# A change to a kernel

A Trainium2 kernel in raw Bass. Each change is traced through the code before it is run; then its result is given, and at the end why.

## The inputs

From the reference program:

~~~python
kernel_name = 'mk_prb_d2_jaxref_r8_c2f5c0'
~~~

The reference program's inputs, by name, type and shape:

~~~text
L0_attn_x: float32 [4, 512, 256]
L0_attn_wq: float32 [256, 256]
L0_attn_bq: float32 [256]
L0_attn_wk: float32 [256, 256]
L0_attn_bk: float32 [256]
L0_attn_wv: float32 [256, 256]
L0_attn_bv: float32 [256]
L0_attn_wo: float32 [256, 256]
L0_attn_bo: float32 [256]
L0_ffn_router_weight: float32 [32, 256]
L0_ffn_e_bias: float32 [32]
L0_ffn_Wg: float32 [32, 176, 256]
L0_ffn_Wu: float32 [32, 176, 256]
L0_ffn_Wd: float32 [32, 256, 176]
L0_ffn_sWg: float32 [352, 256]
L0_ffn_sWu: float32 [352, 256]
L0_ffn_sWd: float32 [256, 352]
L1_attn_Wq: float32 [16, 256]
L1_attn_Wk: float32 [16, 256]
L1_attn_Wog: float32 [256, 256]
L1_attn_Wig: float32 [256, 256]
L1_attn_g_weight: float32 [256]
L1_ffn_gate_weight: float32 [8, 256]
L1_ffn_gate_w: float32 [8, 176, 256]
L1_ffn_up_w: float32 [8, 176, 256]
L1_ffn_down_w: float32 [8, 256, 176]
L1_ffn_sh_gate_w: float32 [352, 256]
L1_ffn_sh_up_w: float32 [352, 256]
L1_ffn_sh_down_w: float32 [256, 352]
~~~

## The kernel

This version passes the check below. Parts that the changes do not touch are left out, as marked.

~~~python
from contextlib import ExitStack
import numpy as np
import concourse.bass as bass
from concourse import mybir
F32 = mybir.dt.float32
F32R = mybir.dt.float32r
I32 = mybir.dt.int32
U32 = mybir.dt.uint32
ALU = mybir.AluOpType
ACT = mybir.ActivationFunctionType
AX_X = mybir.AxisListType.X
P = 128
D = 256
KD = D // P
BATCH, SEQ = 4, 512
T = BATCH * SEQ
BLK = 512
NBLK = T // BLK
NT = T // P
HT = NT // 2
HEAD = 16
NH = P // HEAD
LN_EPS = 1e-5
TINY = 1e-8
E0, G0, F0 = 32, 8, 176
TOPG0, TOPK0, SCALE0 = 4, 8, 2.5
E1, G1, F1 = 8, 4, 176
TOPG1, TOPK1 = 2, 2
SHARED = 2 * F0
SC = 3
FH = F0 // 2
PAIRS = HT * P * TOPK0
NB = PAIRS // P + E0 - 1
SLOTS = NB * P
XB_RING, WD_RING, YB_RING, YK_RING = 4, 3, 3, 6
FILL_ROWS = 5
FILLS = SLOTS // (P * FILL_ROWS)
SCATTERS = HT * TOPK0
FILL_DEPTH, SCATTER_DEPTH = 2, 4
W_EARLY = 13
W_CHUNKS = ((0, W_EARLY), (W_EARLY, 19), (19, 26), (26, E0))
EXPERT_BYTES = KD * 2 * F0 * 4
NB1 = HT * TOPK1 + E1 - 1
SLOTS1 = NB1 * P
SCATTERS1 = HT * TOPK1
CH = 32
NCH = SEQ // CH
GLA_SCALE = float(HEAD) ** -0.5
QUARTERS = 4
C_ID, C_HEADS, C_CAUSAL, C_NEGL, C_START = 0, P, 2 * P, 3 * P, 4 * P
C_TRI = C_START + SEQ
C_EPS = C_TRI + G1 * G1
C_HSEL = C_EPS + 1
C_THR = C_HSEL + NH
C_PIDX = C_THR + HT
C_ALL = C_PIDX + 1
V_BQ, V_GW, V_ROUTE0 = 0, 2, 4
V_ROUTE1 = V_ROUTE0 + KD * E0
V_ALL = V_ROUTE1 + KD * E1
R_BKV, R_BO, R_EB = 0, 2 * D, 3 * D
R_ALL = R_EB + E0
KVW = P + 2
SW = P + NH
STD_AT, WIDTH_AT, LOGITS_AT, ROUTE_AT = 0, 2, 6, 7
PLACE_AT = ROUTE_AT + 6
TABLE_AT = PLACE_AT + 2
KQ_AT, DECAY_AT, CHUNKS_AT = 0, 2, 8
MEAN_AT = CHUNKS_AT + NCH
OUT_AT = MEAN_AT + NBLK + 1
LAST_STEP = OUT_AT + 4 * NBLK
class Block:
    def __init__(self, layer, half, b, routed):
        self.layer, self.half, self.b, self.routed = layer, half, b, routed
        self.tile, self.part = HT * half + b // 2, b % 2
# ... lines 75 to 82 stand in the diff
    _k.g, _k.n, _k.before, _k.added = _g, len(ROUTED), len(ROUTED), _added
    if _k.routed:
        ROUTED.append(_k)
    elif _k.part == 1:
        _added += 1
ALL_BLOCKS = len(BLOCKS)
# ... lines 89 to 102 stand in the diff
EXPERT_ROW_AT = (12, 14)
def needed(n):
    return n > 0
def build(nc, x_nat, w_attn, sh_gu, sh_dn, wgu0, wdn0, wgu1, wdn1, sh_gu1, sh_dn1, vecs, rows, consts, w_gla, out):
    with ExitStack() as ctx:
        def sem(name):
            return ctx.enter_context(nc.semaphore(name))
        def f(ap):
            return ap.bitcast(F32)
        banks = ctx.enter_context(nc.psum_tensor("banks", [P, 8, BLK], F32))
        bank = [banks[:, i, :] for i in range(8)]
        def region(start, limit):
            cursor = [start]
            def at(name, shape, dt=F32):
                size = 4
                for n in shape[1:]:
# ... lines 119 to 129 left out
        HI_AT = W_AT + E0 * EXPERT_BYTES
# ... lines 131 to 136 left out
        acc = main("acc", [P, NT, D])
        tok = main("tok", [P, NT, D])
        wgu = main("wgu", [P, E0, KD, 2 * F0])
# ... lines 140 to 145 left out
        bn = small("bn", [P, NT, 6])
        mean_var = small("mean_var", [P, NT, 2])
        rstd = small("rstd", [P, NT])
        slot_idx = small("slot_idx", [P, NT, TOPK0], U32)
        wk = small("wk", [P, NT, TOPK0])
        table = small("table", [1, 2, 96], I32)
        table1 = small("table1", [1, 2, 32], I32)
        score1 = small("score1", [P, NT, E1])
        pick1 = small("pick1", [P, NT, E1])
        rep1 = small("rep1", [P, NT, E1])
        group1 = small("group1", [P, NT, G1])
        rank1 = small("rank1", [P, NT, 8])
        top1 = small("top1", [P, NT, 8])
        tot1 = small("tot1", [P, NT, 1])
# ... lines 160 to 170 left out
        top_slot1 = small("top_slot1", [P, NT, 8])
        slot_idx1 = small("slot_idx1", [P, NT, TOPK1], U32)
        wk1_eq = small("wk1_eq", [P, HT, TOPK1, E1])
        wk1 = small("wk1", [P, NT, TOPK1])
        rms = small("rms", [P, NT])
# ... lines 176 to 184 left out
        early = region(W_AT + W_EARLY * EXPERT_BYTES, SP_AT)
# ... lines 186 to 196 left out
        wk_eq = early("wk_eq", [P, HT, TOPK0, E0])
        score = early("score", [P, NT, E0])
        pick = early("pick", [P, NT, E0])
        rep = early("rep", [P, NT, E0])
        group = early("group", [P, NT, G0])
        rank = early("rank", [P, NT, G0])
        top = early("top", [P, NT, 8])
        tot = early("tot", [P, NT, 1])
        mask = early("mask", [P, 2, E0, HT])
        upto = early("upto", [P, E0, HT])
        slot = early("slot", [P, 2, HT, E0])
        n_blocks = early("n_blocks", [P, 2, E0])
        ends = early("ends", [P, 2, E0])
        bases = early("bases", [P, 2, E0])
        is_end = early("is_end", [P, 2, E0])
        e_col = early("e_col", [P, 2, 1])
        top_slot = early("top_slot", [P, NT, TOPK0])
# ... lines 214 to 218 left out
        over = beside("over", [P, E0, HT])
        reset = beside("reset", [P, E0, HT])
# ... lines 221 to 223 left out
        kq = late("kq", [P, KD, 2, BATCH, P])
        q_bd = late("q_bd", [P, NCH, BATCH, CH])
        k_bd = late("k_bd", [P, NCH, BATCH, CH])
        e_bd = late("e_bd", [P, NCH, BATCH, CH])
# ... lines 228 to 230 left out
        x_chunk = late("x_chunk", [P, 2, KD, BATCH, CH])
# ... lines 232 to 252 left out
        w_in = [sem(f"w_in{c}") for c in range(len(W_CHUNKS))]
# ... lines 254 to 277 left out
        slots_done = sem("slots_done")
        expert_done = sem("expert_done")
        table_mm = sem("table_mm")
        table_done = sem("table_done")
        wk_done = sem("wk_done")
# ... lines 283 to 288 left out
        sh_dn_mm = sem("sh_dn_mm")
# ... lines 290 to 307 left out
        attn_added = sem("attn_added")
        x_tp = sem("x_tp")
        xt_done = sem("xt_done")
        gu_mm = sem("gu_mm")
# ... lines 312 to 361 left out
        block = ctx.enter_context(nc.Block())
        def blk(c):
            return slice(c * BLK, (c + 1) * BLK)
        def of_ring(n, s, size):
            return len(range(s, n, size))
        def whole(ap):
            return ap.rearrange("p a n -> p (a n)")
        @block.sync
        def _(sp):
            def tokens_in(c):
                sp.dma_start(acc[:, 4 * c:4 * c + 4, :], x_nat[blk(c), :].rearrange("(j p) d -> p j d", p=P))\
                    .then_inc(x_in[c], 16)
            def fill(h):
                rows_ = xg[h].rearrange("(n p r) d -> n p (r d)", p=P, r=FILL_ROWS)
                for n in range(FILLS * h, FILLS * (h + 1)):
                    s = n % FILL_DEPTH
                    if n >= FILL_DEPTH:
                        sp.wait_ge(fill_in[s], 16 * (n // FILL_DEPTH))
                    sp.dma_start(rows_[n - FILLS * h], zeros[:]).then_inc(fill_in[s], 16)
            def experts_in(c):
                first, last = W_CHUNKS[c]
                sp.dma_start(wgu[:, first:last], wgu0[:, first:last]).then_inc(w_in[c], 16)
            tokens_in(0)
            sp.dma_start(cst[:], consts).then_inc(const_in, 16)
            tokens_in(1)
            sp.dma_start(vec[:], vecs).then_inc(rows_in, 16)
            sp.dma_start(row[:], rows.partition_broadcast(P)).then_inc(rows_in, 16)
            sp.dma_start(shw[:], sh_gu).then_inc(shared_in, 16)
            tokens_in(2)
            tokens_in(3)
            sp.dma_start(shd[:], sh_dn).then_inc(shared_in, 16)
            sp.wait_ge(zeros_made, 1)
            fill(0)
            sp.dma_start(w0[:], w_attn).then_inc(w0_in, 16)
            experts_in(0)
            fill(1)
            for h in range(2):
                for first in range(0, NB1, FILL_ROWS):
                    r = min(FILL_ROWS, NB1 - first)
                    sp.dma_start(xg1[h][first * P:(first + r) * P, :].rearrange("(p r) d -> p (r d)", r=r),
                                 zeros[:, 0:r * D]).then_inc(fill1_in, 16)
            sp.wait_ge(attn_added, NT)
            sp.wait_ge(wk_done, 2)
            sp.wait_ge(table_done, 2)
            def block_rows(k):
                x, y = (xg, xg1)[k.layer], k.n % XB_RING
                if k.b == 0 and k.layer == 0:
                    for s in range(SCATTER_DEPTH):
                        sp.wait_ge(scat_in[s], 16 * of_ring(SCATTERS * (k.half + 1), s, SCATTER_DEPTH))
                elif k.b == 0:
                    sp.wait_ge(scat1_in[k.half], 16 * SCATTERS1)
                if k.n >= XB_RING:
                    sp.wait_ge(x_tp, k.n - XB_RING + 1)
                sp.dma_start(xb[:, y, :], x[k.half][k.b * P:(k.b + 1) * P, :]).then_inc(xb_in[y], 16)
            def down_weights(k):
                s = k.n % WD_RING
                src = (wdn0, wdn1)[k.layer]
                if k.layer == 0:
                    e = sp.value_load(table[0:1, k.half, k.b:k.b + 1], min_val=0, max_val=E0 - 1)
                else:
                    if k.b == 0:
                        sp.wait_ge(table1_done, k.half + 1)
                    e = sp.value_load(table1[0:1, k.half, k.b:k.b + 1], min_val=0, max_val=E1 - 1)
                if k.n >= WD_RING:
                    sp.wait_ge(d_mm, ROUTED[k.n - WD_RING].g + 1)
                sp.dma_start(wd[:, s].rearrange("p a n -> p (a n)"),
                             src[bass.ds(e, 1), :, :].rearrange("a p n -> p (a n)")).then_inc(wd_in[s], 16)
            def block_out(k):
                y = (yg, yg1)[k.layer][k.half]
                sp.wait_ge(y_done, k.n + 1)
                sp.dma_start(y[k.b * P:(k.b + 1) * P, :], yb[:, k.n % YB_RING, :]).then_inc(y_st[k.n % YB_RING], 16)
            for k in BLOCKS[0:4]:
                block_rows(k)
            for k in BLOCKS[0:2]:
                down_weights(k)
            experts_in(1)
            for g in range(ALL_BLOCKS + 1):
                if g >= 1 and BLOCKS[g - 1].routed:
                    block_out(BLOCKS[g - 1])
                if g + 2 < ALL_BLOCKS and BLOCKS[g + 2].routed:
                    down_weights(BLOCKS[g + 2])
                if g + 4 < ALL_BLOCKS and BLOCKS[g + 4].routed:
                    block_rows(BLOCKS[g + 4])
                if g in (4, 10):
                    experts_in(2 + (4, 10).index(g))
                if g == 16:
                    sp.dma_start(shw1[:], sh_gu1).then_inc(shared1_in, 16)
                    sp.dma_start(shd1[:], sh_dn1).then_inc(shared1_in, 16)
                    sp.dma_start(w1_raw[:], w_gla).then_inc(gla_in, 16)
                if g in (NB + 68, NB + 74):
                    e = E1 // 2 * (NB + 68, NB + 74).index(g)
                    sp.wait_ge(gu_mm, NB + 64)
                    sp.dma_start(wgu_1[:, e:e + E1 // 2], wgu1[:, e:e + E1 // 2]).then_inc(wgu1_in, 16)
            for c in range(NBLK):
                sp.wait_ge(y_turned, 2 * c + 2)
                sp.wait_ge(combined, GATHERS if c >= 2 else GATHERS - SCATTERS1)
                sp.dma_start(out[blk(c), :].rearrange("(j p) d -> p j d", p=P), acc[:, 4 * c:4 * c + 4, :])\
                    .then_inc(stored, 16)
            sp.wait_ge(stored, 16 * NBLK)
        @block.gpsimd
        def _(pool):
            v = nc.gpsimd
            v.memset(zeros[:], 0.0).then_inc(zeros_made, 1)
            v.memset(mean_w[:], 1.0 / D)
# ... lines 466 to 480 left out
            def rows_out(h):
                pool.wait_ge(slots_done, h + 1)
                for s in range(FILL_DEPTH):
                    pool.wait_ge(fill_in[s], 16 * of_ring(FILLS * (h + 1), s, FILL_DEPTH))
                for i in range(SCATTERS):
# ... lines 486 to 490 left out
                    if h == 1:
                        pool.wait_ge(gu_mm, 1 + i)
                    elif i < SCATTERS // 2:
                        pool.wait_ge(sh_dn_mm, 5 + i // 3)
                    else:
                        pool.wait_ge(kv_mm, 1 + (i - SCATTERS // 2) // 2)
                    pool.indirect_dma_start(xg[h], bass.IndirectOffsetOnAxis(ap=slot_idx[:, t, k:k + 1], axis=0),
                                            tok[:, t, :], None).then_inc(scat_in[s], 16)
            def outputs_in(layer, h):
                per, y = (TOPK0, TOPK1)[layer], (yg, yg1)[layer][h]
                idx = (slot_idx, slot_idx1)[layer]
                done = NB * (h + 1) if layer == 0 else LAYER0_BLOCKS + NB1 * (h + 1)
                for s in range(YB_RING):
                    pool.wait_ge(y_st[s], 16 * of_ring(done, s, YB_RING))
                for i in range(HT * per):
                    n = HT * per * h + i + 2 * SCATTERS * layer
                    t, k = HT * h + i // per, i % per
                    if n >= YK_RING:
                        pool.wait_ge(combined, n - YK_RING + 1)
                    pool.indirect_dma_start(yk[:, n % YK_RING, :], None, y,
                                            bass.IndirectOffsetOnAxis(ap=idx[:, t, k:k + 1], axis=0))\
                        .then_inc(yk_in[n % YK_RING], 16)
            def rows_out1(h):
                pool.wait_ge(slots1_done, h + 1)
# ... lines 515 to 520 stand in the diff
            rows_out(1)
            outputs_in(0, 0)
            rows_out1(0)
            outputs_in(0, 1)
            pool.wait_ge(gu_mm, LAYER0_BLOCKS)
            pool.wait_ge(gla_in, 16)
            for z in (q_bd, k_bd, e_bd):
                v.memset(z[:], 0.0)
            v.memset(s_st[:, 0, :], 0.0).then_inc(bd_clear, 1)
            v.memset(kq[:], 0.0).then_inc(pool_chain, 1)
            pool.wait_ge(pool_chain, 3)
            raw = w1_raw[:, :, 0:2 * HEAD].rearrange("p k (w h) -> p k w h", w=2)
            for b in range(BATCH):
                v.tensor_copy(kq[:, :, :, b, 32 * b:32 * b + HEAD], raw).then_inc(kq_made, 1)
            rows_out1(1)
            outputs_in(1, 0)
            outputs_in(1, 1)
        @block.tensor
        def _(pe):
# ... lines 540 to 549 left out
            def logits0(h):
                pe.wait_ge(rows_in, 32)
                pe.wait_ge(normed, 4 * h + 4)
                for t in range(HT):
                    for k in range(KD):
                        mm = pe.matmul(bank[7][:, t * E0:(t + 1) * E0],
                                       xn[:, k, (HT * h + t) * P:(HT * h + t + 1) * P],
                                       vec[:, V_ROUTE0 + k * E0:V_ROUTE0 + (k + 1) * E0], start=k == 0, stop=k == 1)
                mm.then_inc(logits_done, 1)
            def slot_sums(h):
# ... lines 560 to 562 left out
                if h:
                    pe.wait_ge(slots_done, h)
# ... lines 565 to 569 left out
                pe.matmul(bank[7][:, D:D + E0], ones[:], upto[:, :, HT - 1],
                          start=True, stop=True, skip_group_check=True).then_inc(slot_mm, 1)
            def expert_row(h):
                pe.wait_ge(expert_done, h + 1)
                pe.matmul(bank[7][0:1, 3 * P:3 * P + NB], e_col[:, h, :], cst[:, C_ID:C_ID + NB],
# ... lines 575 to 591 left out
            def shared_turn(t):
# ... lines 593 to 595 left out
                for c, at in enumerate((0, P, SHARED - P)):
                    mm = pe.transpose(bank[4][:, c * P:(c + 1) * P], sh_h[:, t % 2, at:at + P], eye)
                mm.then_inc(sh_tp, 1)
            def shared_down(t):
# ... lines 600 to 605 left out
                mm.then_inc(sh_dn_mm, 1)
# ... lines 607 to 613 left out
            for t in range(NT):
                if t + 1 < NT:
                    shared_gate(t + 1)
                shared_turn(t)
                if t + 1 < NT:
# ... lines 619 to 626 left out
                if t in SLOT_SUMS_AT:
                    slot_sums(SLOT_SUMS_AT.index(t))
                if t in EXPERT_ROW_AT:
                    expert_row(EXPERT_ROW_AT.index(t))
            def kv_product(t):
                b, j = divmod(t, 4)
                if t == 0:
                    pe.wait_ge(w0_in, 16)
                    pe.wait_ge(sh_hid, NT)
                if t >= 2:
                    pe.wait_ge(kv_biased, t - 1)
                if b >= 2 and j < 2:
                    pe.wait_ge(attn_added, 4 * (b - 2) + 3 + j)
                for k in range(KD):
                    mm = pe.matmul(bank[j % 2][:], xn[:, k, t * P:(t + 1) * P], w0[:, k, D:3 * D],
                                   start=k == 0, stop=k == 1)
                mm.then_inc(kv_mm, 1)
# ... lines 644 to 659 left out
            def ratio_product(t):
# ... lines 661 to 665 left out
                else:
                    pe.wait_ge(sh_added, NT)
# ... lines 668 to 671 left out
            def attn_turn(b, k):
# ... lines 673 to 675 left out
                elif k == 0:
                    pe.wait_ge(table_done, 2)
# ... lines 678 to 680 left out
            def out_product(t):
                b, j = divmod(t, 4)
                pe.wait_ge(attn_turned, 2 * b + 2)
                if j < 2:
                    pe.wait_ge(kv_biased, min(4 * b + 8, NT))
                if t >= 2:
                    pe.wait_ge(attn_added, t - 1)
                for k in range(KD):
                    mm = pe.matmul(bank[j % 2][:, 0:D], at_[:, k, j * P:(j + 1) * P], w0[:, k, 3 * D:4 * D],
                                   start=k == 0, stop=k == 1)
                mm.then_inc(projected, 1)
# ... lines 692 to 697 left out
                mm.then_inc(x_tp, 1)
            expert = [None, None]
            def block_expert(k):
                if k.layer == 0:
                    expert[k.g % 2] = pe.value_load(table[0:1, k.half, k.b:k.b + 1], min_val=0, max_val=E0 - 1)
                elif k.routed:
                    if k.b == 0:
                        pe.wait_ge(table1_done, k.half + 1)
                    expert[k.g % 2] = pe.value_load(table1[0:1, k.half, k.b:k.b + 1], min_val=0, max_val=E1 - 1)
            def block_up(k, c):
                if c == 0:
                    if k.g >= 2:
                        pe.wait_ge(hid_done, k.g - 1)
                    if k.routed:
                        pe.wait_ge(xt_done, k.n + 1)
                if k.layer == 0:
                    if c == 0:
                        for part, (first, _) in enumerate(W_CHUNKS):
                            if k.g == first:
                                pe.wait_ge(w_in[part], 16)
                    rows_ = xt[:, k.n % 2, c, :]
                    weights = wgu[:, bass.ds(expert[k.g % 2], 1), c, :].rearrange("p a n -> p (a n)")
                elif k.routed:
                    if c == 0 and k.b == 0:
                        pe.wait_ge(wgu1_in, 32)
                    rows_ = xt[:, k.n % 2, c, :]
                    weights = wgu_1[:, bass.ds(expert[k.g % 2], 1), c, :].rearrange("p a n -> p (a n)")
                else:
                    if c == 0 and k.b == 0:
                        pe.wait_ge(shared1_in, 32)
                        pe.wait_ge(normed1, QUARTERS * (k.half + 1))
                    rows_ = xn[:, c, k.tile * P:(k.tile + 1) * P]
                    weights = shw1[:, k.part, c, :]
                mm = pe.matmul(bank[2 + k.g % 2][:, 0:2 * F0], rows_, weights,
                               start=c == 0, stop=c == 1, skip_group_check=True)
                if c == 1:
                    mm.then_inc(gu_mm, 1)
            def block_hidden_turn(k):
                pe.wait_ge(hid_done, k.g + 1)
                if k.g >= 1:
                    pe.wait_ge(ht_done, k.g)
                for c in range(2):
                    mm = pe.transpose(bank[6][0:FH, c * P:(c + 1) * P], hb_[:, k.g % 2, c * FH:(c + 1) * FH], eye)
                mm.then_inc(ht_tp, 1)
            def block_down(k):
                pe.wait_ge(ht_done, k.g + 1)
                start = k.routed or k.part == 0
                if k.routed:
                    pe.wait_ge(wd_in[k.n % WD_RING], 16 * (k.n // WD_RING + 1))
                if start and k.before:
                    pe.wait_ge(y_done, k.before)
                if start and k.added:
                    pe.wait_ge(sh1_added, k.added)
                for c in range(2):
                    weights = wd[:, k.n % WD_RING, c, :] if k.routed else shd1[:, k.part, c, :]
                    mm = pe.matmul(bank[7][:, 0:D], ht[:, k.g % 2, c, :], weights, start=start and c == 0,
                                   stop=c == 1 and (k.routed or k.part == 1), skip_group_check=True)
                mm.then_inc(d_mm, 1)
            for b in range(BATCH + 1):
                for j in range(4):
                    if b < BATCH:
                        kv_product(4 * b + j)
                    if b >= 1:
                        ratio_product(4 * (b - 1) + j)
                if b < BATCH:
                    query_product(b, 0)
                    query_product(b, 1)
                if b >= 1:
                    attn_turn(b - 1, 0)
                    attn_turn(b - 1, 1)
                    for j in range(4):
                        out_product(4 * (b - 1) + j)
                if b < BATCH:
                    state_product(b, 0)
                    state_product(b, 1)
            side = bank[5]
            def prepare(h, n, end):
                if end == 1:
                    return
                if WIDTH_AT <= n < LOGITS_AT:
                    q = n - WIDTH_AT
                    u = QUARTERS * h + q
                    pe.wait_ge(nat1_normed, u + 1)
                    if u:
                        pe.wait_ge(normed1, u)
                    if h and q == 0:
                        pe.wait_ge(table1_done, 1)
                    for k in range(KD):
                        for j in range(2):
                            mm = pe.transpose(side[:, (2 * k + j) * P:(2 * k + j + 1) * P],
                                              tok[:, HT * h + 2 * q + j, k * P:(k + 1) * P], eye)
                    mm.then_inc(width1_tp, 1)
                elif n == LOGITS_AT:
                    pe.wait_ge(normed1, QUARTERS * (h + 1))
# ... lines 792 to 798 left out
                elif n == PLACE_AT:
# ... lines 800 to 806 left out
                elif n == TABLE_AT:
                    pe.wait_ge(expert1_done, h + 1)
                    pe.matmul(side[0:1, 2 * P:2 * P + NB1], e_col1[:, h, :], cst[:, C_ID:C_ID + NB1],
                              start=True, stop=True, skip_group_check=True).then_inc(table1_mm, 1)
            def recurrence_product(w):
                pe.wait_ge(normed1, 2 * QUARTERS)
                pe.wait_ge(kq_made, BATCH)
                for b in range(BATCH):
# ... lines 815 to 878 left out
            def recur(n, end):
# ... lines 880 to 888 left out
                elif OUT_AT <= n < LAST_STEP:
                    c, part = divmod(n - OUT_AT, 4)
                    if part < 2:
                        gate_product(c, part)
                    else:
                        output_turn(c, part - 2)
            def steps(g, end):
                for h in range(2):
                    prepare(h, g - PREP_AT[h], end)
                recur(g - RECUR_AT, end)
            block_turn(BLOCKS[0])
            block_turn(BLOCKS[1])
            block_expert(BLOCKS[0])
            block_expert(BLOCKS[1])
            block_up(BLOCKS[0], 0)
            block_up(BLOCKS[0], 1)
            for g in range(END_AT):
                nxt = BLOCKS[g + 1] if g + 1 < ALL_BLOCKS else None
                if nxt:
                    block_up(nxt, 0)
                if g < ALL_BLOCKS:
                    block_hidden_turn(BLOCKS[g])
                if nxt:
                    block_up(nxt, 1)
                if g + 2 < ALL_BLOCKS:
                    block_expert(BLOCKS[g + 2])
                if g + 2 < ALL_BLOCKS and BLOCKS[g + 2].routed:
                    block_turn(BLOCKS[g + 2])
                steps(g, 0)
                if g < ALL_BLOCKS:
                    block_down(BLOCKS[g])
                steps(g, 1)
        @block.scalar
        def _(act):
# ... lines 923 to 932 left out
            def scores(h):
                act.wait_ge(logits_done, h + 1)
                v.activation(score[:, HT * h:HT * h + HT].rearrange("p t e -> p (t e)"), bank[7][:, 0:HT * E0],
# ... lines 936 to 941 left out
            def shared_turned(t):
                act.wait_ge(sh_tp, t + 1)
                if t >= 2:
                    act.wait_ge(sh_dn_mm, t - 1)
# ... lines 946 to 955 left out
            for t in range(NT):
                if t + 1 < NT:
# ... lines 958 to 969 left out
                act.wait_ge(q_mm, u + 1)
                if b >= 2:
                    act.wait_ge(ratio_mm, 4 * (b - 1))
                v.activation(qf[:, b % 2, m, :], bank[2 + m], ACT.Identity, bias=vec[:, V_BQ + m:V_BQ + m + 1])\
                    .then_inc(q_biased, 1)
            def query_exp(b):
                act.wait_ge(q_min, 2 * b + 2)
                e = qx[:].rearrange("p m n -> p (m n)")
                v.activation(e, e, ACT.Exp).then_inc(q_exped, 1)
            def attn_out(b, k):
                act.wait_ge(attn_tp, 2 * b + k + 1)
                if b >= 1:
                    act.wait_ge(projected, 4 * b)
                v.copy(at_[:, k, :], bank[6 + k]).then_inc(attn_turned, 1)
            for b in range(BATCH + 1):
                if b < BATCH:
                    kv_exp(b)
                    query_bias(b, 0)
                    query_bias(b, 1)
                if b >= 1:
                    attn_out(b - 1, 0)
                    attn_out(b - 1, 1)
                if b < BATCH:
                    query_exp(b)
            def block_turned(k):
                act.wait_ge(x_tp, k.n + 1)
                if k.n >= 2:
                    act.wait_ge(gu_mm, ROUTED[k.n - 2].g + 1)
                v.copy(xt[:, k.n % 2].rearrange("p k n -> p (k n)"), bank[4][:, 0:D]).then_inc(xt_done, 1)
            def block_silu(k):
                act.wait_ge(gu_mm, k.g + 1)
                if k.g >= 2:
                    act.wait_ge(hid_done, k.g - 1)
                v.activation(sg[:, k.g % 2, :], bank[2 + k.g % 2][:, 0:F0], ACT.Silu).then_inc(sg_done, 1)
            def block_result(k):
                act.wait_ge(d_mm, k.g + 1)
                if k.n >= YB_RING:
                    act.wait_ge(y_st[k.n % YB_RING], 16 * (k.n // YB_RING))
                v.copy(yb[:, k.n % YB_RING, :], bank[7][:, 0:D]).then_inc(y_done, 1)
            def prepare(h, n, end):
                tiles = slice(HT * h, HT * h + HT)
                if end == 1:
# ... lines 1012 to 1029 left out
            def o_out(i):
                act.wait_ge(o_mm, i + 1)
                for m in range(KD):
                    cp = v.copy(o_t[:, m, :].rearrange("p (b c s) -> p c b s", b=BATCH, s=CH)[:, i],
                                bank[1][:, m * P:(m + 1) * P].rearrange("p (b s) -> p b s", b=BATCH))
# ... lines 1035 to 1040 left out
            def recur(n, end):
# ... lines 1042 to 1056 left out
                elif n == MEAN_AT + NBLK:
                    act.wait_ge(ms_mm, NBLK)
                    v.activation(rms[:], bank[0][:, 0:NT], ACT.Sqrt, bias=eps).then_inc(rms_std, 1)
# ... lines 1060 to 1065 left out
            def steps(g, end):
                for h in range(2):
                    prepare(h, g - PREP_AT[h], end)
                recur(g - RECUR_AT, end)
            block_turned(BLOCKS[0])
            block_turned(BLOCKS[1])
            block_silu(BLOCKS[0])
            for g in range(END_AT):
                if g + 1 < ALL_BLOCKS:
                    block_silu(BLOCKS[g + 1])
                if g + 2 < ALL_BLOCKS and BLOCKS[g + 2].routed:
                    block_turned(BLOCKS[g + 2])
                steps(g, 0)
                if g < ALL_BLOCKS and BLOCKS[g].routed:
                    block_result(BLOCKS[g])
                steps(g, 1)
        @block.vector
        def _(dve):
# ... lines 1084 to 1089 left out
            def stats(tiles):
                for t in tiles:
                    last = v.bn_stats(bn[:, t, :], acc[:, t, :])
                link(last)
                for t in tiles:
                    last = v.bn_aggr(mean_var[:, t, :], bn[:, t, :])
                return last
# ... lines 1097 to 1102 left out
            def norm_apply(c):
                dve.wait_ge(std_done, c + 1)
                link(v.reciprocal(rstd[:, 4 * c:4 * c + 4], rstd[:, 4 * c:4 * c + 4]))
                for t in range(4 * c, 4 * c + 4):
                    last = normalise(t, tok[:, t, :])
                last.then_inc(nat_normed, 1)
            def route0(h, piece):
# ... lines 1110 to 1113 left out
                if piece == 0:
                    dve.wait_ge(score_done, h + 1)
                    eb = row[:, R_EB:R_EB + E0].unsqueeze(1).to_broadcast([P, HT, E0])
# ... lines 1117 to 1135 left out
                elif piece == 2:
                    link(v.tensor_tensor(gr, rest, gr, ALU.not_equal))
                    link(v.tensor_tensor(pk.rearrange("p t (g e) -> p t g e", g=G0),
                                         pk.rearrange("p t (g e) -> p t g e", g=G0),
                                         gr.unsqueeze(3).to_broadcast([P, HT, G0, E0 // G0]), ALU.mult))
# ... lines 1141 to 1151 left out
                elif piece == 6:
                    link(v.tensor_scalar(total, total, 1e-20, None, ALU.add))
                    link(v.reciprocal(total, total))
                    link(v.tensor_tensor(rp, rp, total.to_broadcast([P, HT, E0]), ALU.mult))
# ... lines 1156 to 1167 left out
            def place(h):
# ... lines 1169 to 1172 left out
                link(v.tensor_tensor(over[:], bank[7][:, D:D + E0].unsqueeze(2).to_broadcast([P, E0, HT]),
                                     cst[:, C_THR:C_THR + HT].unsqueeze(1).to_broadcast([P, E0, HT]), ALU.is_gt))
                link(v.tensor_reduce(nb, over[:], AX_X, ALU.add))
                link(v.tensor_tensor_scan(end, ones[:, 0:E0], nb, 0.0, ALU.mult, ALU.add))
                link(v.tensor_tensor(base, end, nb, ALU.subtract))
                link(v.tensor_scalar(base, base, float(P), 1.0, ALU.mult, ALU.add))
                link(v.tensor_tensor(slot[:, h], bank[7][:, 0:D].rearrange("p (t e) -> p t e", e=E0),
                                     base.unsqueeze(1).to_broadcast([P, HT, E0]), ALU.add))
# ... lines 1181 to 1184 left out
                v.tensor_scalar(slot_idx[:, tiles], top_slot[:, tiles], -1.0, None, ALU.add).then_inc(slots_done, 1)
            def block_experts(h):
                link(v.tensor_scalar(is_end[:, h], ends[:, h], cst[:, C_PIDX:C_PIDX + 1], None, ALU.is_le))
                link(v.tensor_reduce(e_col[:, h], is_end[:, h], AX_X, ALU.add))
                v.tensor_scalar(e_col[:, h], e_col[:, h], float(E0 - 1), None, ALU.min).then_inc(expert_done, 1)
            def expert_table(h):
                dve.wait_ge(table_mm, h + 1)
                v.tensor_copy(table[0:1, h, 0:NB], bank[7][0:1, 3 * P:3 * P + NB]).then_inc(table_done, 1)
            def slot_weights(h):
                tiles = slice(HT * h, HT * h + HT)
                shape = [P, HT, TOPK0, E0]
# ... lines 1196 to 1199 left out
                ins.then_inc(wk_done, 1)
# ... lines 1201 to 1225 left out
            def shared_add(t):
                dve.wait_ge(sh_dn_mm, t + 1)
# ... lines 1228 to 1240 left out
            for t in range(NT):
# ... lines 1242 to 1246 left out
            shared_add(NT - 1)
            def kv_bias(t):
                b, j = divmod(t, 4)
                dve.wait_ge(kv_mm, t + 1)
                if b >= 2:
                    dve.wait_ge(state_mm, 2 * (b - 1))
                v.tensor_tensor(kv[:, b % 2, j, :, 0:P], bank[j % 2].rearrange("p (g n) -> p g n", n=P),
                                row[:, R_BKV:R_BKV + 2 * D].rearrange("p (g n) -> p g n", n=P), ALU.add)\
                    .then_inc(kv_biased, 1)
                dve.wait_ge(kv_biased, t + 1)
                v.tensor_scalar(kvx[:, j, :].rearrange("p (g n) -> p g n", n=P), kv[:, b % 2, j, 0:2, 0:P],
                                0.0, None, ALU.min).then_inc(kv_min, 1)
# ... lines 1259 to 1265 left out
            def keys_full(b):
                dve.wait_ge(kv_exped, b + 1)
                for g in range(2):
                    last = elu_plus_one(kv[:, b % 2, :, g, 0:P], kvx[:, :, g * P:(g + 1) * P])
                last.then_inc(kv_full, 1)
# ... lines 1271 to 1276 left out
                    dve.wait_ge(ratio_mm, 4 * b)
                own_ = bank[4][:, hb * KVW:hb * KVW + P + 1]
                v.tensor_tensor(state[:, hb, 0:P], own_[:, 0:P], cst[:, C_HEADS:C_HEADS + P], ALU.mult)
                v.tensor_scalar(state[:, hb, P:SW], cst[:, C_HSEL:C_HSEL + NH], own_[:, P:P + 1], None,
                                ALU.mult).then_inc(state_masked, 1)
            def ratio(t):
                both = bank[5][:, 0:2 * SW].rearrange("p (a n) -> p a n", a=2)
                dve.wait_ge(ratio_mm, t + 1)
                link(v.tensor_scalar(inv[:], both[:, :, P:SW], TINY, None, ALU.add))
                link(v.reciprocal(inv[:], inv[:]))
                if t >= 4:
                    dve.wait_ge(attn_tp, t // 4 * 2)
                v.tensor_tensor(a_nat[:, t % 4].rearrange("p (a h e) -> p a h e", a=2, h=NH),
                                both[:, :, 0:P].rearrange("p a (h e) -> p a h e", h=NH),
                                inv[:].unsqueeze(3).to_broadcast([P, 2, NH, HEAD]), ALU.mult).then_inc(attn_nat, 1)
            def attn_add(t):
                dve.wait_ge(projected, t + 1)
                v.tensor_tensor(acc[:, t, :], bank[t % 2][:, 0:D], acc[:, t, :], ALU.add).then_inc(attn_added, 1)
            for b in range(BATCH + 1):
                for j in range(4):
                    if b < BATCH:
                        kv_bias(4 * b + j)
                    if b >= 1:
                        ratio(4 * (b - 1) + j)
                if b < BATCH:
                    query_min(b, 0)
                    query_min(b, 1)
                    keys_full(b)
                if b >= 1:
                    attn_add(4 * (b - 1))
                    attn_add(4 * (b - 1) + 1)
                if b < BATCH:
                    queries_full(b)
                if b >= 1:
                    attn_add(4 * (b - 1) + 2)
                    attn_add(4 * (b - 1) + 3)
                if b < BATCH:
                    mask_state(b, 0)
                    mask_state(b, 1)
                if b < 2:
                    slot_weights(b)
            def block_hidden_turned(k):
                dve.wait_ge(ht_tp, k.g + 1)
                if k.g >= 2:
                    dve.wait_ge(d_mm, k.g - 1)
                v.tensor_copy(ht[:, k.g % 2].rearrange("p c n -> p (c n)"), bank[6][0:FH, 0:D]).then_inc(ht_done, 1)
            def block_hidden(k):
                dve.wait_ge(sg_done, k.g + 1)
                if k.g >= 2:
                    dve.wait_ge(ht_tp, k.g - 1)
                v.tensor_tensor(hb_[:, k.g % 2, :], sg[:, k.g % 2, :], bank[2 + k.g % 2][:, F0:2 * F0], ALU.mult)\
                    .then_inc(hid_done, 1)
            def block_shared(k):
                dve.wait_ge(d_mm, k.g + 1)
                v.tensor_tensor(acc[:, k.tile, :], bank[7][:, 0:D], acc[:, k.tile, :], ALU.add).then_inc(sh1_added, 1)
            def combine(n):
                layer = int(n >= 2 * SCATTERS)
                t, k = divmod(n - 2 * SCATTERS * layer, (TOPK0, TOPK1)[layer])
# ... lines 1335 to 1340 left out
                if layer == 0 and k == TOPK0 - 1:
                    dve.wait_ge(combined, n + 1)
                    last = stats((t,))
                    if t % HT == HT - 1:
                        last.then_inc(var1_done, 1)
# ... lines 1346 to 1357 left out
            def route1(h, n):
# ... lines 1359 to 1380 left out
                elif n == ROUTE_AT + 3:
                    for t in range(HT):
                        last = v.max(best[:, t, :], masked[:, t, :])
                    link(last)
                    link(v.memset(best[:, :, TOPK1:8], 3e38))
                elif n == ROUTE_AT + 4:
                    for t in range(HT):
                        last = v.match_replace(rest[:, t, :], best[:, t, :], masked[:, t, :], -3e38)
                    link(last)
# ... lines 1390 to 1398 left out
                elif n == PLACE_AT:
# ... lines 1400 to 1413 left out
                    v.tensor_scalar(slot_idx1[:, tiles], top_slot1[:, tiles, 0:TOPK1], -1.0, None, ALU.add)\
                        .then_inc(slots1_done, 1)
                elif n == PLACE_AT + 1:
# ... lines 1417 to 1420 left out
                elif n == TABLE_AT:
                    dve.wait_ge(table1_mm, h + 1)
                    v.tensor_copy(table1[0:1, h, 0:NB1], bank[5][0:1, 2 * P:2 * P + NB1]).then_inc(table1_done, 1)
                    shape = [P, HT, TOPK1, E1]
                    link(v.tensor_tensor(wk1_eq[:], slot1[:].unsqueeze(2).to_broadcast(shape),
                                         top_slot1[:, tiles, 0:TOPK1].unsqueeze(3).to_broadcast(shape),
# ... lines 1427 to 1429 left out
            def prepare(h, n, end):
                if end == 0:
                    return
                if STD_AT <= n < STD_AT + 2:
# ... lines 1434 to 1437 left out
                    for q in range(2 * (n - STD_AT), 2 * (n - STD_AT) + 2):
                        for j in range(2):
                            t = HT * h + 2 * q + j
                            last = normalise(t, tok[:, t, :])
                        last.then_inc(nat1_normed, 1)
                route1(h, n)
            def decays(part):
                decay, first = std[:, 0, :], std[:, 1, :]
                starts = cst[:, C_START:C_START + SEQ]
                h = SEQ // 2
                if part == 0:
                    dve.wait_ge(gla_act, 3)
                    link(v.tensor_tensor(first, decay, starts, ALU.mult))
                    link(v.tensor_tensor(decay, decay, first, ALU.subtract))
                    link(v.tensor_tensor_scan(run[:], decay, first, 0.0, ALU.mult, ALU.add))
                elif part == 1:
                    link(v.reciprocal(first[:, 0:h], run[:, 0:h]))
                elif part == 2:
                    link(v.reciprocal(first[:, h:SEQ], run[:, h:SEQ]))
                elif part == 3:
                    v.scalar_tensor_tensor(out=rec_q[:], in0=rec_q[:], scalar=GLA_SCALE, in1=run[:],
                                           op0=ALU.mult, op1=ALU.mult)
                    link(v.tensor_tensor(rec_k[:], rec_k[:], first, ALU.mult))
# ... lines 1461 to 1464 left out
                else:
                    dve.wait_ge(decays_done, 1)
                    dve.wait_ge(bd_clear, 1)
                    for b in range(2 * (part - 4), 2 * (part - 4) + 2):
# ... lines 1469 to 1471 left out
                    if part == 5:
                        cp.then_inc(gla_ready, 1)
            def chunk_values(i):
                if i >= 2:
                    dve.wait_ge(v_tp, i - 1)
                v.tensor_copy(x_chunk[:, i % 2], xn[:].rearrange("p k (b c s) -> p c k b s", b=BATCH, s=CH)[:, i])\
# ... lines 1478 to 1501 left out
            def output_add(c, a):
                dve.wait_ge(y1_tp, 2 * c + a + 1)
                for j in range(2):
                    t = 4 * c + 2 * a + j
                    last = v.scalar_tensor_tensor(out=acc[:, t, :], in0=bank[5][:, j * D:(j + 1) * D],
                                                  scalar=rms[:, t:t + 1], in1=acc[:, t, :],
                                                  op0=ALU.mult, op1=ALU.add)
                last.then_inc(y_turned, 1)
            def recur(n, end):
# ... lines 1511 to 1523 left out
                if OUT_AT <= n < LAST_STEP:
                    c, part = divmod(n - OUT_AT, 4)
                    if part < 2:
                        output(c, part)
                    else:
                        output_add(c, part - 2)
            def steps(g, end):
                for h in range(2):
                    prepare(h, g - PREP_AT[h], end)
                recur(g - RECUR_AT, end)
            block_hidden(BLOCKS[0])
            for g in range(END_AT):
                if g < ALL_BLOCKS:
                    block_hidden_turned(BLOCKS[g])
                if g + 1 < ALL_BLOCKS:
                    block_hidden(BLOCKS[g + 1])
                steps(g, 0)
                for n in COMBINE_AT.get(g, ()):
                    combine(n)
                if g < ALL_BLOCKS and not BLOCKS[g].routed and BLOCKS[g].part == 1:
                    block_shared(BLOCKS[g])
# ... lines 1545 to 1575 left out
def kernel(**inputs):
# ... lines 1577 to 1587 left out
    data = {
# ... lines 1589 to 1593 left out
        "wdn0": _down(a["L0_ffn_Wd"]).reshape(E0, FH, 2 * D),
# ... lines 1595 to 1612 left out
    return np.ascontiguousarray(got).reshape(BATCH, SEQ, D)
~~~

## The check

Each version is built for the chip and then run in the instruction-level simulator with its race detector on. The run must end, and the outputs must be finite and agree with the reference within bounds. A version can fail by a data race, a semaphore race, a deadlock, NaN or inf, wrong values, a read of memory that it has not written, or a refusal by the build. The simulator fills memory that was never written with NaN and refuses most reads of bytes that still belong to an earlier tile. The race detector takes semaphore waits and drains, with what follows from them, as order. Queue order serves between TensorE's matmuls and transposes, except in the row-tile case below; on another engine it does not order a compute instruction's write after an earlier compute instruction's read, whatever the distance. It also counts as data races, when nothing orders them, two engines on one PSUM bank and 32-partition quadrant, reads included; two matmuls from different row tiles of one tiling mode into one bank and quadrant; and two Pool instructions in which different Q7 cores both read or both write the same 16 partitions, the cores being counted from each operand's start partition. A wait on an engine's compute instruction covers its earlier compute instructions. Most reads of SBUF or PSUM bytes last written under another tensor's name are refused, padding included.

## Change 1, to the kernel above

~~~diff
--- before.py
+++ after.py
@@ -75,8 +75,7 @@
         self.g = self.n = self.before = self.added = 0
 BLOCKS = [Block(0, _h, _b, True) for _h in range(2) for _b in range(NB)]
 BLOCKS += [Block(1, 0, _b, False) for _b in range(2 * HT)] + [Block(1, 0, _b, True) for _b in range(NB1)]
-BLOCKS += [Block(1, 1, _b, False) for _b in range(HT)] + [Block(1, 1, _b, True) for _b in range(NB1)]
-BLOCKS += [Block(1, 1, _b, False) for _b in range(HT, 2 * HT)]
+BLOCKS += [Block(1, 1, _b, False) for _b in range(2 * HT)] + [Block(1, 1, _b, True) for _b in range(NB1)]
 ROUTED = []
 _added = 0
 for _g, _k in enumerate(BLOCKS):
@@ -89,14 +88,14 @@
 LAYER0_BLOCKS = 2 * NB
 SHARED1 = 2 * HT
 GATHERS = 2 * SCATTERS + 2 * SCATTERS1
-PREP_AT = (NB + 8 + SCATTERS, LAYER0_BLOCKS + 3 + (SCATTERS - 1) * 2 // 5 + 1)
+PREP_AT = (NB + 9 + SCATTERS * 4 // 5, LAYER0_BLOCKS + 3 + SCATTERS // 2)
 COMBINE_AT = {}
 for _n in range(SCATTERS):
-    COMBINE_AT.setdefault(NB + 8 + _n, []).append(_n)
-    COMBINE_AT.setdefault(LAYER0_BLOCKS + 3 + _n * 2 // 5, []).append(SCATTERS + _n)
+    COMBINE_AT.setdefault(NB + 8 + _n * 4 // 5, []).append(_n)
+    COMBINE_AT.setdefault(LAYER0_BLOCKS + 3 + _n // 2, []).append(SCATTERS + _n)
 for _n in range(SCATTERS1):
     COMBINE_AT.setdefault(PREP_AT[1] + TABLE_AT + 8 + _n * 2 // 3, []).append(2 * SCATTERS + _n)
-    COMBINE_AT.setdefault(ALL_BLOCKS - HT + 3 + _n * 2 // 5, []).append(2 * SCATTERS + SCATTERS1 + _n)
+    COMBINE_AT.setdefault(ALL_BLOCKS + 2 + _n // 2, []).append(2 * SCATTERS + SCATTERS1 + _n)
 RECUR_AT = PREP_AT[1] + LOGITS_AT + 2
 END_AT = max(RECUR_AT + LAST_STEP, max(COMBINE_AT) + 1)
 SLOT_SUMS_AT = (2, 9)
@@ -515,6 +514,8 @@
                 pool.wait_ge(fill1_in, 16 * 2 * -(-NB1 // FILL_ROWS))
                 for t in range(HT * h, HT * h + HT):
                     for k in range(TOPK1):
+                        i = TOPK1 * (t - HT * h) + k
+                        pool.wait_ge(gu_mm, PREP_AT[h] + PLACE_AT + 3 + (i if h == 0 else i * 2 // 3))
                         pool.indirect_dma_start(xg1[h], bass.IndirectOffsetOnAxis(ap=slot_idx1[:, t, k:k + 1], axis=0),
                                                 tok[:, t, :], None).then_inc(scat1_in[h], 16)
             rows_out(0)
~~~

### Trace

1. Hunks in order.
   - BLOCKS: the sixteen layer 1, half 1 shared blocks now all precede the 23 routed ones. This touches the indices `g`, `n`, `before` and `added`.
   - PREP_AT and COMBINE_AT: the trips of layer 1 preparation (`side` = bank 5, `tok`, `xn`, `normed1`) and of the combines (`yk`, `combined`) move. RECUR_AT and END_AT follow.
   - `rows_out1`: a new Pool wait on `gu_mm` stands before each layer 1 scatter (`scat1_in`, `xg1`, `slot_idx1`).

2. Constants. HT = 8 and PAIRS = 8·128·8 = 8192, so NB = 64 + 31 = 95. SCATTERS = 64 and LAYER0_BLOCKS = 190. NB1 = 16 + 7 = 23 and SCATTERS1 = 16.
   The stages are STD 0..1, WIDTH 2..5, LOGITS 6, ROUTE 7..12, PLACE 13..14, TABLE 15.

3. Block order. Half 0 shared blocks are g = 190..205 and half 0 routed are 206..228.
   Before the change, half 1 was shared 229..236, routed 237..259, shared 260..267. After it, shared is 229..244 and routed 245..267. ALL_BLOCKS stays 268.
   Tiles are `HT * half + b // 2`, so half 1 shared covers 8..15 as before. `part` alternates in adjacent blocks, so each two-block bank 7 accumulation stays adjacent. The first block's `before` and `added` come from the same loop, so the bank 7 waits follow the new list. This hunk closes for indexing.

4. Half 0 schedule. The combines sit at 103 + n·4//5, the last at 103 + 50 = 153. PREP_AT[0] = 95 + 9 + 51 = 155.
   Widths run at 157..160, placement at 168, the table at 170. The consumer `pe.wait_ge(normed1, QUARTERS * (k.half + 1))` for block 190 (value 4) is issued in trip 189, long after PE has issued the transposes of trips 157..160. Half 0 closes.
   Two combines now fall in some trips. The six-slot yk ring still has `pool.wait_ge(combined, n - YK_RING + 1)` before each refill. The matching DVE wait inside `combine` is left out, but it is not edited.

5. Half 1 schedule. The combines sit at 193 + n//2, the last at 193 + 31 = 224. PREP_AT[1] = 193 + 32 = 225, where the old value was 193 + 25 + 1 = 219.
   Widths run for n = 2..5, so u = 4 at trip 227, u = 5 at 228, u = 6 at 229 and u = 7 at 230. The old trips were 221..224.

6. Question: does PE issue all four transpose quarters of half 1 before it needs them? The first half 1 shared block is g = 229 with b = 0. Its `block_up(nxt, 0)` stands at the head of PE's trip 228.
   There `if c == 0 and k.b == 0:` leads to `pe.wait_ge(normed1, QUARTERS * (k.half + 1))`, which is a wait for 8.
   At that point PE has run `steps(227, 0)`, which issued u = 4 only. The u = 5 transposes belong to `steps(228, 0)`, after this wait on the same instruction stream, and u = 6 and u = 7 come in trips 229 and 230.

7. Question: can `normed1` reach 8 without those transposes? In PE's `prepare`, `if u: pe.wait_ge(normed1, u)` guards the reuse of bank 5 by quarter u. So one increment answers each quarter: the transposes of u = 7 need only 7, and logits of half 1 need 8.
   The copies that increment it are on lines left out (ACT `prepare`). They carry data out of `side` after `width1_tp`, which stands at 5 when PE blocks. The printed counts give `normed1` = 5 at most against a wait for 8.
   PE waits on the copy, and the copy waits on a transpose that PE has queued later. No other engine issues these transposes.
   In the old order the wait in trip 228 came after trip 224, so it was met. This is a cycle that does not depend on timing.

8. The new Pool waits, half 0. The threshold is 155 + 13 + 3 + i = 171..186. The first reader is `block_rows` of block 206, in SP's trip 202. PE can finish blocks up to 185 without those rows, so `gu_mm` reaches 186 freely. This closes.

9. The new Pool waits, half 1. The threshold is 225 + 16 + i·2//3: i = 0 gives 241, i = 7 gives 245, i = 8 gives 246, i = 15 gives 251.
   The first routed block of half 1 is 245. SP's `block_rows` for it waits `scat1_in[1]` ≥ 16·16 = 256, which means all sixteen scatters.
   PE's `block_turn` for 245 is issued in trip 243, after `block_up` of 244 has brought `gu_mm` to 245. Block 245's own matmul needs `xt_done`, hence `x_tp`, hence the rows. So `gu_mm` stops at 245.
   Pool stops at i = 8, waiting for 246, and eight scatters never start. This is a second cycle, and it would hold even if step 7's were absent.

10. Legality and new accesses. The added Pool line is a plain semaphore wait of an integer computed at build time, and no operand changes engine or memory. `i` ranges over 0..15 and shadows nothing that is read afterwards in the printed lines. No buffer grows.
    The late combines at ALL_BLOCKS + 2 + n//2 = 270..277 stay inside END_AT, which is taken as a maximum.
    The store waits (`combined` ≥ 144 or 160) keep their counts.

11. Earlier trips. Before trip 228 the changes are the earlier half 0 preparation and the denser combines.
    `normalise` in half 0 writes `tok` tiles 0..7 from trip 155. The half 0 scatters that read those tiles are covered by `scat_in`, which SP waited on before block 0's rows. The half 1 scatters read tiles 8..15.
    Bank 5 in trips 155..170 is used only by preparation in the printed lines, since recurrence starts at 233. No earlier race shows.

12. Weighing. The certain fault met first is PE's wait for `normed1` ≥ 8 at the head of trip 228, with three of the four half 1 transpose groups still behind it. The second certain fault is the Pool wait for 246 and more against a `gu_mm` held at 245. Both are cycles on every schedule, so the forecast is a hang.

Verdict before the run: it deadlocks (chance of passing: 3 in 100).

### Result

The version deadlocked.

~~~text
DeadlockException: Deadlock detected!
simulate(): machine quiescent with 9 timeline(s) still parked — deadlock:
  Core 0: PE waits for ACT, ACT waits for PE.
  Core 0: PE is stuck at I-15230 (Matmult, kernel.py:732): normed1 (Sem198) is 5 and must be >= 8. ACT I-18887 (TensorCopy, kernel.py:1020) would add 1, but comes 2 instructions after I-18884, where ACT is stuck; 2 more instructions would add to it.
  Core 0: ACT is stuck at I-18884 (EventSemaphore, just before kernel.py:1004): gu_mm (Sem186) is 229 and must be >= 230. PE I-15235 (Matmult, kernel.py:732) would add 1, but comes 4 instructions after I-15230, where PE is stuck; 38 more instructions would add to it.
  Core 0: DVE is stuck at I-21918 (EventSemaphore, just before kernel.py:1323): ht_tp (Sem189) is 228 and must be >= 229. PE I-15234 (Matmult, kernel.py:741) would add 1, but comes 3 instructions after I-15230, where PE is stuck; 39 more instructions would add to it.
  Core 0: SP is stuck at I-4312 (DMACopy, kernel.py:431): y_done (Sem192) is 212 and must be >= 213. ACT I-18890 (TensorCopy, kernel.py:1009) would add 1, but comes 4 instructions after I-18884, where ACT is stuck; 23 more instructions would add to it.
  Core 0: PL is stuck at I-6021 (EventSemaphore, just before kernel.py:519): slots1_done (Sem204) is 1 and must be >= 2. DVE I-22080 (TensorScalarPtr, kernel.py:1415) would add 1, but comes 103 instructions after I-21918, where DVE is stuck.
~~~

## Trying a fix

Steps 6 and 7 found this fault: PE at `normed1` 5 against 8, with ACT's next copy behind `gu_mm` 230. Step 9 found the hidden one, Pool's threshold 246. A repair needs waits per quarter and thresholds of at most 245. The last combines also move: `combine` and `output_add` likely race on tile 11, sharing trip 273.

~~~diff
--- before.py
+++ after.py
@@ -96,5 +96,5 @@
 for _n in range(SCATTERS1):
     COMBINE_AT.setdefault(PREP_AT[1] + TABLE_AT + 8 + _n * 2 // 3, []).append(2 * SCATTERS + _n)
-    COMBINE_AT.setdefault(ALL_BLOCKS + 2 + _n // 2, []).append(2 * SCATTERS + SCATTERS1 + _n)
+    COMBINE_AT.setdefault(ALL_BLOCKS + 2 + _n // 4, []).append(2 * SCATTERS + SCATTERS1 + _n)
 RECUR_AT = PREP_AT[1] + LOGITS_AT + 2
 END_AT = max(RECUR_AT + LAST_STEP, max(COMBINE_AT) + 1)
@@ -516,5 +516,5 @@
                     for k in range(TOPK1):
                         i = TOPK1 * (t - HT * h) + k
-                        pool.wait_ge(gu_mm, PREP_AT[h] + PLACE_AT + 3 + (i if h == 0 else i * 2 // 3))
+                        pool.wait_ge(gu_mm, PREP_AT[h] + PLACE_AT + 3 + (i if h == 0 else i // 4))
                         pool.indirect_dma_start(xg1[h], bass.IndirectOffsetOnAxis(ap=slot_idx1[:, t, k:k + 1], axis=0),
                                                 tok[:, t, :], None).then_inc(scat1_in[h], 16)
@@ -727,5 +727,6 @@
                     if c == 0 and k.b == 0:
                         pe.wait_ge(shared1_in, 32)
-                        pe.wait_ge(normed1, QUARTERS * (k.half + 1))
+                    if c == 0 and k.b % 4 == 0:
+                        pe.wait_ge(normed1, QUARTERS * k.half + k.b // 4 + 1)
                     rows_ = xn[:, c, k.tile * P:(k.tile + 1) * P]
                     weights = shw1[:, k.part, c, :]
~~~

Block 229 now needs only `normed1` 5; 6, 7 and 8 are asked in trips 232, 236 and 240, after their transposes in trips 228 to 230. Pool's half 1 thresholds become 241 to 244, below the 245 that PE reaches without routed rows. The last combines run in trips 270 to 273, each two trips or more before `output_add` of its tile. The remaining risk is the recurrence, which now runs further past the last block, on lines left out. A pass is the likelier outcome. Chance of passing: 72 in 100.

The patched version passed the check.

The run confirms the three hunks together; the patched version was not run on a chip. It cures the hang and keeps the block order and the preparation trips. Waits per quarter were not needed as such: with `PREP_AT[1]` and the layer 0 combines of half 1 back at their old trips, all four transposes would also stand before the wait in trip 228. It gives up some pacing: half 1 scatters go four per `gu_mm` count, the last combines four per trip. The race on tile 11 was a guess at left-out lines of `combine`, and no run tested it. Tile 15 shared trip 277 likewise; the same hunk separates it.

## Why change 1 failed

A wait must not stand ahead, on its own stream, of work that its count needs. `PREP_AT[1]` at 219 had put the half 1 transposes in trips 221..224, ahead of the wait in trip 228; at 225 they fall in 227..230. A chip would hang too. The Trainium skill, in "Debugging Trainium Hangs", lists unsatisfiable semaphore waits as a cause of hangs.

The trace in hindsight. The forecast was right. Step 6 decided it by placing the wait for 8 in trip 228 with only u = 4 issued. Step 7 rested on left-out ACT lines; the message settles the count and that ACT adds to it.

Step 11 is false: "Before trip 228 the changes are the earlier half 0 preparation and the denser combines". The layer 0 combines of half 1, from trip 193, became sparser, two per trip instead of 2.5 on average, ending at 224 instead of 218, and half 1 preparation moved later, to 225.

Step 9's second fault recounts correctly, but no run showed it: Pool was parked earlier on `slots1_done`, and the patched version lowers those thresholds in the same try.

To carry over. When a software-pipelined schedule is moved, list for each consumer the trip in which its wait is issued, including one-block lookahead such as `block_up(nxt, 0)`, and check that every producer on the same engine stream is issued earlier. For a wait added to pace a producer, check that the counter can reach the threshold without that producer's output.
